# Three-bank ring for the score maxima, a single bank for the attention output, and a retimed slot schedule with an earlier row scatter

A Trainium2 kernel in raw Bass, reviewed for correctness before it was run.

## The reference

~~~python
import numpy as np
import jax
import jax.numpy as jnp
def _softmax(x, axis=-1):
    return jax.nn.softmax(x, axis=axis)
def _gelu(x):
    return jax.nn.gelu(x, approximate=True)
def _silu(x):
    return jax.nn.silu(x)
def _sigmoid(x):
    return jax.nn.sigmoid(x)
def _layernorm(x, axis=-1, eps=1e-05):
    m = jnp.mean(x, axis=axis, keepdims=True)
    v = jnp.var(x, axis=axis, keepdims=True)
    return (x - m) / jnp.sqrt(v + eps)
def _scatter_add(tgt, idx, src, axis=0):
    return tgt.at[idx].add(src)
def _segment_sum(src, seg, n):
    return jax.ops.segment_sum(src, seg, n)
kernel_name = 'mk_adaln_d1_jaxref_r8_e9f245'
def setup_inputs(seed: int=0):
    np.random.seed(seed)
    _w = jnp.asarray
    def _L0_attn_setup():
        import jax, jax.numpy as jnp
        import numpy as np
        B, T, D, H = (2, 256, 128, 16)
        DH = D // H
        key = jax.random.key(seed)
        k1, k2, k3 = jax.random.split(key, 3)
        x = jax.random.normal(k1, (B, T, D), dtype=jnp.float32)
        Wqkv = jax.random.normal(k2, (D, 3 * D), dtype=jnp.float32) * (1.0 / np.sqrt(D))
        Wproj = jax.random.normal(k3, (D, D), dtype=jnp.float32) * (1.0 / np.sqrt(D))
        return {'x': x, 'Wqkv': Wqkv, 'Wproj': Wproj}
    _L0_attn_in = _L0_attn_setup()
    def _L0_ffn_setup():
        import jax, jax.numpy as jnp
        import numpy as np
        B, T, D, DFF, E = (4, 256, 128, 512, 8)
        key = jax.random.key(seed)
        ks = jax.random.split(key, 4)
        s_in = 1.0 / np.sqrt(D)
        s_ff = 1.0 / np.sqrt(DFF)
        return {'x': jax.random.normal(ks[0], (B, T, D), dtype=jnp.float32), 'gate_W': jax.random.normal(ks[1], (D, E), dtype=jnp.float32) * s_in, 'gate_b': jnp.zeros((E,), dtype=jnp.float32), 'W1': jax.random.normal(ks[2], (E, D, DFF), dtype=jnp.float32) * s_in, 'b1': jnp.zeros((E, DFF), dtype=jnp.float32), 'W2': jax.random.normal(ks[3], (E, DFF, D), dtype=jnp.float32) * s_ff, 'b2': jnp.zeros((E, D), dtype=jnp.float32)}
    _L0_ffn_in = _L0_ffn_setup()
    _L0_c = _w((lambda *s: np.random.randn(*s).astype(np.float32) * 0.05)(16, 128))
    _L0_wmod = _w((lambda *s: np.random.randn(*s).astype(np.float32) * 0.05)(128, 6 * 128) * 128 ** (-0.5))
    _d = {'L0_attn_x': _L0_attn_in['x'], 'L0_attn_Wqkv': _L0_attn_in['Wqkv'], 'L0_attn_Wproj': _L0_attn_in['Wproj'], 'L0_ffn_gate_W': _L0_ffn_in['gate_W'], 'L0_ffn_gate_b': _L0_ffn_in['gate_b'], 'L0_ffn_W1': _L0_ffn_in['W1'], 'L0_ffn_b1': _L0_ffn_in['b1'], 'L0_ffn_W2': _L0_ffn_in['W2'], 'L0_ffn_b2': _L0_ffn_in['b2'], 'L0_c': _L0_c, 'L0_wmod': _L0_wmod}
    _x0 = _d['L0_attn_x']
    _d['L0_attn_x'] = jax.random.normal(jax.random.fold_in(jax.random.key(seed), 1), (16, 512, 128), dtype=_x0.dtype)
    del _x0
    return _d
def reference(L0_attn_x, L0_attn_Wqkv, L0_attn_Wproj, L0_ffn_gate_W, L0_ffn_gate_b, L0_ffn_W1, L0_ffn_b1, L0_ffn_W2, L0_ffn_b2, L0_c, L0_wmod):
    def _L0_attn_ref(x, Wqkv, Wproj):
        import jax, jax.numpy as jnp
        import numpy as np
        B, T, D, H = (2, 256, 128, 16)
        DH = D // H
        Bx, Tx, C = x.shape
        qkv = x @ Wqkv
        q, k, v = jnp.split(qkv, 3, axis=-1)
        def rs(t):
            return t.reshape(Bx, Tx, H, DH).transpose(0, 2, 1, 3)
        q, k, v = (rs(q), rs(k), rs(v))
        scale = 1.0 / jnp.sqrt(jnp.asarray(DH, dtype=x.dtype))
        att = jnp.einsum('bhqd,bhkd->bhqk', q, k) * scale
        causal = jnp.tril(jnp.ones((Tx, Tx), dtype=bool))
        att = jnp.where(causal[None, None, :, :], att, jnp.asarray(-jnp.inf, dtype=att.dtype))
        att = jax.nn.softmax(att, axis=-1)
        out = jnp.einsum('bhqk,bhkd->bhqd', att, v)
        out = out.transpose(0, 2, 1, 3).reshape(Bx, Tx, C)
        return out @ Wproj
    def _L0_ffn_ref(x, gate_W, gate_b, W1, b1, W2, b2):
        import jax, jax.numpy as jnp
        import numpy as np
        B, T, D, DFF, E = (4, 256, 128, 512, 8)
        b, t, d = x.shape
        num_experts = gate_W.shape[-1]
        logits = jnp.einsum('btd,de->bte', x, gate_W) + gate_b
        top1 = jnp.argmax(logits, axis=-1).reshape(-1)
        flat_x = x.reshape(b * t, d)
        out = jnp.zeros_like(flat_x)
        for e in range(num_experts):
            mask = (top1 == e).astype(x.dtype)[:, None]
            h = jax.nn.gelu(flat_x * mask @ W1[e] + b1[e], approximate=False)
            out = out + (h @ W2[e] + b2[e]) * mask
        return out.reshape(b, t, d)
    x = L0_attn_x
    mod = (_silu(L0_c) @ L0_wmod).reshape(L0_c.shape[0], 6, 1, -1)
    sa, ca, ga, sb, cb, gb = (mod[:, 0], mod[:, 1], mod[:, 2], mod[:, 3], mod[:, 4], mod[:, 5])
    ga = (2 * (ga >= 0) - 1) * jnp.maximum(jnp.abs(ga), 0.25)
    gb = (2 * (gb >= 0) - 1) * jnp.maximum(jnp.abs(gb), 0.25)
    h = _layernorm(x, axis=-1) * (1 + ca) + sa
    x = x + ga * _L0_attn_ref(h, L0_attn_Wqkv, L0_attn_Wproj)
    h = _layernorm(x, axis=-1) * (1 + cb) + sb
    x = x + gb * _L0_ffn_ref(h, L0_ffn_gate_W, L0_ffn_gate_b, L0_ffn_W1, L0_ffn_b1, L0_ffn_W2, L0_ffn_b2)
    return x
_drawn_inputs = setup_inputs
def setup_inputs(seed=0):
    import zlib
    import numpy as np
    out = dict(_drawn_inputs(seed))
    spreads = {'L0_ffn_gate_b': (0.0, 0.1), 'L0_ffn_b1': (0.0, 0.483), 'L0_ffn_b2': (0.0, 0.333)}
    factors = {}
    for name, (base, spread) in spreads.items():
        noise = np.random.default_rng([zlib.crc32(name.encode()), seed]).standard_normal(out[name].shape)
        drawn = base * np.exp(spread * noise) if base else spread * noise
        out[name] = jnp.asarray(drawn.astype(out[name].dtype))
    for name, factor in factors.items():
        out[name] = (out[name] * factor).astype(out[name].dtype)
    return out
~~~

## The kernel before

This version passed the check below.

Parts that the change does not touch are left out, as marked.

~~~python
from contextlib import ExitStack
import concourse.bass as bass
from concourse import mybir
ALU = mybir.AluOpType
ACT = mybir.ActivationFunctionType
F32 = mybir.dt.float32
BF16 = mybir.dt.bfloat16
I32 = mybir.dt.int32
U32 = mybir.dt.uint32
AX_X = mybir.AxisListType.X
P = 128
PARTS = 3
MAX_ROW = 96
NEG = -1e30
BANK = 512
EPS = 1e-5
SLOTS = 40
GROUP_SLOTS = 10
PE_XT, PE_Q, PE_K, PE_V = 3, 7, 11, 13
PE_AT, PE_PROJ, PE_H2T, PE_LOGIT, PE_LOGIT_T, PE_RANK, PE_MAX_T = 16, 19, 27, 30, 33, 37, 35
PV_SLOTS = (3, 5, 7, 9)
def sn_units_at(q):
    return range(min(SLOTS, 5 * q // 4), min(SLOTS, 5 * (q + 1) // 4))
def block_kernel(nc, x, Wqkv, Wproj, gate_W, gate_b, W1, b1, W2, b2, c, wmod, out):
    NB, T, D = x.shape
    E = gate_W.shape[1]
    DFF = W1.shape[2]
    H = 16
    DH = D // H
    NT = T // P
    NG = H // 4
    N = NB * T
    SCALE = float(DH) ** -0.5
    ROWS = PARTS * PARTS * DH
    CAP = N + P
    SPARE = E * CAP
    RW = 388
    IDX = 3 * D
    TILES = N // P + E
    FC = DFF // P
    RING = 4
    NO_TOKEN = float(2 * N)
    assert T == BANK and D == P and NT == 4 and NG == 4 and NB % 2 == 0 and NB >= 6 and TILES % RING == 0
    parts_d = nc.dram_tensor("parts_d", [2, PARTS, DH, H, T], BF16).ap()
    mod_d = nc.dram_tensor("mod_d", [NB, 4, D], F32).ap()
    rows_d = nc.dram_tensor("rows_d", [E * CAP + P, RW], F32).ap()
    b1_d = nc.dram_tensor("b1_d", [PARTS, E * DFF], BF16).ap()
    b2_d = nc.dram_tensor("b2_d", [PARTS, E * D], BF16).ap()
    ctx = ExitStack()
    with ctx:
        def sb(name, shape, dt=F32):
            return ctx.enter_context(nc.sbuf_tensor(name, shape, dt))
        def psum(name, shape, dt=F32):
            return ctx.enter_context(nc.psum_tensor(name, shape, dt))
        def sem(name):
            return ctx.enter_context(nc.semaphore(name))
        sn_ps = psum("sn_ps", [P, 2, BANK])
        st_ps = psum("st_ps", [P, 2, BANK])
        pv_ps = psum("pv_ps", [P, 2, BANK])
        m0_ps = psum("m0_ps", [P, BANK])
        m1_ps = psum("m1_ps", [P, BANK])
        ident = sb("ident", [P, P])
        ident_b = sb("ident_b", [P, P], BF16)
        causal = sb("causal", [P, P], BF16)
        before = sb("before", [P, P], BF16)
        ones_b = sb("ones_b", [P, P], BF16)
        wqkv = sb("wqkv", [P, 3 * D])
        wproj = sb("wproj", [P, D])
        gate_w = sb("gate_w", [P, 32])
        gate_bias = sb("gate_bias", [P, E])
        rank_of_e = sb("rank_of_e", [P, E])
# ... lines 72 to 85 left out
        NBIAS = (E * DFF + E * D) // P
# ... lines 87 to 149 left out
        t_e_i = sb("t_e_i", [1, TILES], I32)
        base_i = sb("base_i", [1, E], I32)
        pad = sb("pad", [P, RW])
        stack_f = qst[0][:, :, :].rearrange("p h t -> p (h t)").bitcast(F32)
        stack_g = qst[1][:, :, :].rearrange("p h t -> p (h t)").bitcast(F32)
        rows = [stack_f[:, i * RW:(i + 1) * RW] for i in range(RING)]
        h2T_b = [stack_f[:, 2048 + i * P:2048 + (i + 1) * P] for i in range(2)]
        y_b = [stack_f[:, 2560 + i * D:2560 + (i + 1) * D] for i in range(RING)]
        ygb = [stack_f[:, 3200 + i * D:3200 + (i + 1) * D] for i in range(2)]
        hg = [stack_g[:, i * DFF:(i + 1) * DFF] for i in range(2)]
        hgT = [stack_g[:, 1024 + i * DFF:1024 + (i + 1) * DFF] for i in range(2)]
        idx_u = sb("idx_u", [P, RING], U32)
        h_ps, gT_ps, y_ps = sn_ps, st_ps, pv_ps
        hT_ps = [m0_ps, m1_ps]
        w2 = kst[0][:, :, :].rearrange("p h t -> p (h t)").bitcast(F32)[:, 0:E * FC * D]
        bias_rows = probs[0][:, :, :].rearrange("p u t -> p (u t)").bitcast(BF16)
        b1p = bias_rows[0:PARTS, 0:E * DFF]
        b2p = bias_rows[0:PARTS, E * DFF:E * (DFF + D)]
        names = """passed const_done ident_done gate_w_zero w_loaded c_loaded c_exp_done silu_done cT_ready cT_done
            modps_ready modn_done modT_ready modT_done modout_done mod_stored bias_loaded bias_step
            bias_stored bias_rows_loaded stacks_zero stacks_ones vaug_ones pv_zero setup_dve
            pad_done wffn_loaded""".split()
        names += """x_loaded ln1_stat ln1_mv rstd1_add rstd1_done xhat_done xT_ready hT_done qk_ready qk_copied
            r1_done qm_done ql_done v_ready v_copied""".split()
        names += """sn_ready sn_read rmax_done neg_hi neg_rest neg_mid neg_done maxT_ready neg_copied
# ... lines 175 to 182 left out
        S = {n: sem(n) for n in names}
# ... lines 184 to 188 left out
        def after(eng, name, per, b, k):
# ... lines 190 to 193 left out
            eng.wait_ge(s, v)
        def stand(eng):
            eng.sem_inc(S["passed"], 1)
        def after_scatter(eng, b, par):
            after(eng, scattered[par], 32, b - par, 64)
        STACK_DMAS = 4
# ... lines 200 to 209 left out
        def _(sp):
            sp.dma_start(c_in[:, :], c).then_inc(S["c_loaded"], 16)
            sp.dma_start(wmod_sb[:, :], wmod).then_inc(S["c_loaded"], 16)
            sp.dma_start(xin[:, 0, :, :], x[0].rearrange("(t p) d -> p t d", p=P)).then_inc(S["x_loaded"], 16)
            sp.wait_ge(S["gate_w_zero"], 1)
# ... lines 215 to 229 left out
            sp.wait_ge(S["mod_stored"], 16)
            def step(s, p, qkv, mx, soft, close):
                b = s
                if not isinstance(s, int) or s + 1 < NB:
# ... lines 234 to 287 left out
            sp.dma_start(w2.rearrange("p (e c d) -> p e c d", e=E, c=FC),
                         W2.rearrange("e (c p) d -> p e c d", p=P)).then_inc(S["wffn_loaded"], 16)
            sp.wait_ge(S["pv_ready"], NG * NB)
            sp.wait_ge(S["bias_stored"], 32)
            sp.dma_start(b1p, b1_d).then_inc(S["bias_rows_loaded"], 16)
            sp.dma_start(b2p, b2_d).then_inc(S["bias_rows_loaded"], 16)
            sp.wait_ge(S["tab_done"], 1)
            for i in range(2):
                after_scatter(sp, NB - 2 + i, i)
            for e in range(E):
                row = sp.value_load(base_i[0:1, e:e + 1], min_val=0, max_val=SPARE - P)
                sp.dma_start(rows_d[bass.ds(row, P), :], pad[:, :]).then_inc(S["pads_stored"], 16)
            sp.dma_start(rows_d[SPARE:SPARE + P, :], pad[:, :]).then_inc(S["pads_stored"], 16)
            sp.wait_ge(S["pads_stored"], 16 * (E + 1))
            def load(k, r, n):
                if not (isinstance(n, int) and n == 0):
                    after(sp, out_stored[r], 16, n - 1, 16)
                row = sp.value_load(t_row_i[0:1, bass.ds(k, 1)], min_val=0, max_val=SPARE)
                sp.dma_start(rows[r], rows_d[bass.ds(row, P), :]).then_inc(row_loaded[r], 16)
            for r in range(RING):
                load(r, r, 0)
# ... lines 309 to 312 left out
        def _(pool):
# ... lines 314 to 327 left out
            g.memset(ones_b[:, :], 1.0).then_inc(S["const_done"], 1)
            g.memset(ones3[:, :], 1.0).then_inc(S["const_done"], 1)
            g.memset(eps[:, :], EPS).then_inc(S["const_done"], 1)
            g.memset(half[:, :], -0.5).then_inc(S["const_done"], 1)
# ... lines 332 to 345 left out
            for i in range(2):
                g.memset(pack[i][:, :, IDX:RW], 0.0).then_inc(S["ident_done"], 1)
                pool.wait_ge(S["ident_done"], 6 + i)
                g.iota(pack[i][:, :, IDX:IDX + 1], pattern=[[P, NT], [0, 1]], base=(i - 2) * T, channel_multiplier=1,
# ... lines 350 to 353 left out
            for i in range(2):
                g.memset(vaug[i][:, :, :, DH:DH + 1], 1.0).then_inc(S["vaug_ones"], 1)
            pool.wait_ge(S["const_done"], 16)
            def rstd(mv, var, r, add, done, b):
# ... lines 358 to 368 left out
            def mask(b, pair):
# ... lines 370 to 372 left out
                for blocks, n in ((v[:, 0:4:2, 0:P], (2, 1)),
# ... lines 374 to 376 left out
                    last = g.affine_select(out=blocks, in_=blocks, compare_op=ALU.is_ge, fill=0.0, base=0,
                                           pattern=pat, channel_multiplier=-1)
                last.then_inc(S["masked"], 1)
            def step(s, p, qkv, mx, soft, close):
                for q in range(SLOTS):
# ... lines 382 to 387 left out
                    if close and q == 2:
# ... lines 389 to 395 left out
                        col = pack[1 - p][:, :, IDX:IDX + 1]
                        g.tensor_scalar(col, col, float(2 * T), None, op0=ALU.add).then_inc(S["idx_moved"], 1)
                    if qkv and q == 9:
                        if not (isinstance(s, int) and s == 0):
                            pass
                        split(s, 0)
                    if qkv and q == 12:
                        split_last(s, 0)
                    if qkv and q == 13:
                        split(s, 1)
                    if qkv and q == 15:
                        split_last(s, 1)
                    if close and q == 22:
                        after(pool, "ln2_mv", NT, s - 3, NT)
                        after(pool, "xhat2_done", NT, s - 4, NT)
                        rstd(mv2, var2, rstd2, "rstd2_add", "rstd2_done", s - 3)
                    if close and q == 24:
                        b = s - 3
                        mb = modb[:, 1 - p, :, :]
                        after(pool, "xhat2_done", NT, b, NT)
                        g.tensor_tensor(h2m[:, :, :], xhat2[:, :, :],
                                        mb[:, 1, :].unsqueeze(1).to_broadcast([P, NT, D]), op=ALU.mult)\
                            .then_inc(S["h2m_done"], 1)
                        after(pool, "h2m_done", 1, b, 1)
                        g.tensor_tensor(pack[1 - p][:, :, 0:D], h2m[:, :, :],
                                        mb[:, 2, :].unsqueeze(1).to_broadcast([P, NT, D]), op=ALU.add)\
                            .then_inc(S["h2_done"], 1)
                if soft:
                    mask(s - 2, 7)
                if close:
                    b = s - 3
                    after(pool, "pos_u_done", 1, b, 1)
                    after(pool, "x1_done", 1, b, 1)
                    after(pool, "h2_done", 1, b, 1)
                    after(pool, "idx_moved", 1, b, 1)
                    stand(pool)
                    for t in range(NT):
                        g.indirect_dma_start(
                            out=rows_d, out_offset=bass.IndirectOffsetOnAxis(ap=pos_u[:, 1 - p, t:t + 1], axis=0),
                            in_=pack[1 - p][:, t, :], in_offset=None, bounds_check=E * CAP - 1, oob_is_err=False)\
                            .then_inc(scattered[1 - p], 16)
            steps(pool, step)
            def store(k, r, n):
                after(pool, row_loaded[r], 16, n, 16)
                stand(pool)
                g.tensor_copy(idx_u[:, r:r + 1], rows[r][:, IDX:IDX + 1]).then_inc(S["idx_done"], 1)
                pool.wait_ge(S["idx_done"], k + 1)
                pool.wait_ge(S["y_done"], k + 1)
                stand(pool)
                g.indirect_dma_start(
                    out=out.rearrange("b t d -> (b t) d"),
                    out_offset=bass.IndirectOffsetOnAxis(ap=idx_u[:, r:r + 1], axis=0),
                    in_=y_b[r], in_offset=None, bounds_check=N - 1, oob_is_err=False).then_inc(out_stored[r], 16)
            with pool.Fori(0, TILES // RING) as n:
                for r in range(RING):
# ... lines 451 to 454 left out
        def _(act):
# ... lines 456 to 458 left out
            act.wait_ge(S["modT_done"], 2)
            def copy_out(dst, src, name):
                a.activation(dst, src, ACT.Copy).then_inc(S[name], 1)
            def exp(b, q):
                gr = q // GROUP_SLOTS
                if q % GROUP_SLOTS == 0:
                    after(act, "pv_ready", NG, b, gr - 1)
                after(act, "st_ready", SLOTS, b, q + 1)
                a.activation(probs[gr % 2][:, q % GROUP_SLOTS, :], st_ps[:, q % 2, :], ACT.Exp, scale=SCALE)\
                    .then_inc(S["exp_done"], 1)
            def pv_copy(b, gr):
                after(act, "pv_ready", NG, b, gr + 1)
                after(act, "pvT_ready", NG, b, gr - 1)
                copy_out(pvs[:, gr % 2, :], pv_ps[:, gr % 2, :], "pv_copied")
            def step(s, p, qkv, mx, soft, close):
                for q in range(SLOTS):
                    if close and q == 0:
                        pv_copy(s - 3, 2)
                    if close and q == 10:
                        pv_copy(s - 3, 3)
                    if soft and q == 20:
                        pv_copy(s - 2, 0)
                    if soft and q == 30:
                        pv_copy(s - 2, 1)
                    if qkv and q == PE_XT + 1:
                        after(act, "xT_ready", 1, s, 1)
                        after(act, "v_ready", 1, s - 2, 1)
                        a.activation(hT[:, p, :], m0_ps[:, :], ACT.Identity, bias=modT[:, 0, bass.ds(s, 1)],
                                     scale=modT[:, 1, bass.ds(s, 1)]).then_inc(S["hT_done"], 1)
                    for i, at in ((0, PE_Q + 1), (1, PE_K + 1)):
                        if qkv and q == at:
# ... lines 490 to 519 left out
            def gelu(k, r):
                act.wait_ge(S["hB_ready"], k + 1)
                if not (isinstance(k, int) and k < 2):
                    after(act, "gT_ready", 1, k, -1)
                a.activation(hg[r], h_ps[:, r, :], ACT.Gelu).then_inc(S["gelu_done"], 1)
            gelu(0, 0)
            gelu(1, 1)
# ... lines 527 to 529 left out
        @block.tensor
        def _(pe):
            t_ = nc.tensor
            def mm(o, l, r, start=True, stop=True):
                return t_.matmul(o, l, r, start=start, stop=stop, skip_group_check=True)
            pe.wait_ge(S["const_done"], 16)
            pe.wait_ge(S["silu_done"], 1)
            t_.transpose(m0_ps[:, 0:NB], c_silu[:, :], ident[0:NB, 0:NB]).then_inc(S["cT_ready"], 1)
            pe.wait_ge(S["cT_done"], 1)
            mm(m0_ps[0:NB, :], c_T[:, :], wmod_sb[:, 0:BANK])
            mm(m1_ps[0:NB, 0:6 * D - BANK], c_T[:, :], wmod_sb[:, BANK:6 * D]).then_inc(S["modps_ready"], 1)
            for i in range(6):
                last = mm(pv_ps[:, 0, i * NB:(i + 1) * NB], wmod_sb[:, i * D:(i + 1) * D], c_T[:, :])
            last.then_inc(S["modT_ready"], 1)
            pe.wait_ge(S["modn_done"], 2)
            pe.wait_ge(S["modT_done"], 2)
            pe.wait_ge(S["w_loaded"], 64)
            pe.wait_ge(S["stacks_zero"], 8)
            pe.wait_ge(S["stacks_ones"], 2)
            pe.wait_ge(S["vaug_ones"], 2)
            pe.wait_ge(S["pv_zero"], 1)
            def sn_unit(b, par, u):
                gr, pair, k = u // GROUP_SLOTS, u // 5, u % 5
                if u % GROUP_SLOTS == 0:
                    after(pe, stack_loaded[gr], 16 * STACK_DMAS, b, 16 * STACK_DMAS)
                after(pe, "sn_read", SLOTS, b, u - 1)
                o = sn_ps[:, u % 2, :]
                parts = {0: [(0, 3, 0)], 1: [(0, 0, 0), (0, 2, P)], 2: [(1, 3, 0)], 3: [(1, 0, 0), (1, 2, P)],
                         4: [(0, 1, 0), (1, 1, 2 * P)]}[k]
                for hd, t, col in parts:
                    h = 2 * pair + hd
                    mm(o[:, col:col + (t + 1) * P], qst[par][0:ROWS, h, t * P:(t + 1) * P],
                       kst[par][0:ROWS, h, 0:(t + 1) * P], stop=False)
                    last = mm(o[:, col + t * P:col + (t + 1) * P], ident_b[:, :], causal[:, :], start=False)
                last.then_inc(S["sn_ready"], 1)
            def st_unit(b, par, u):
                pair, k = u // 5, u % 5
                if u == 0:
                    after(pe, "max_loaded", 16, b, 16)
                after(pe, "exp_done", SLOTS, b, u - 1)
                o = st_ps[:, u % 2, :]
                parts = {0: [(0, 0, 0)], 1: [(0, 3, 0), (0, 1, P)], 2: [(1, 0, 0)], 3: [(1, 3, 0), (1, 1, P)],
                         4: [(0, 2, 0), (1, 2, 2 * P)]}[k]
                for hd, t, col in parts:
                    h = 2 * pair + hd
                    last = mm(o[:, col:col + T - t * P], kst[par][:, h, t * P:(t + 1) * P],
                              qst[par][:, h, t * P:T])
                last.then_inc(S["st_ready"], 1)
            def pv(b, par, gr, j):
                if j == 0:
                    after(pe, "masked", H // 2, b, 2 * gr + 2)
                    after(pe, "pv_copied", NG, b, gr - 1)
                    after(pe, "v_copied", 1, b, 1)
                for hd in range(4):
                    base_u, X = 5 * (hd // 2), hd % 2
                    u, col = {0: (2 * X, 0), 1: (2 * X + 1, P), 2: (4, 2 * P * X), 3: (2 * X + 1, 0)}[j]
                    last = mm(pv_ps[32 * hd:32 * hd + DH + 1, gr % 2, j * P:T], vaug[par][:, j, 4 * gr + hd, :],
                              probs[gr % 2][:, base_u + u, col:col + T - j * P], start=j == 0, stop=j == NT - 1)
                if j == NT - 1:
                    last.then_inc(S["pv_ready"], 1)
            def pv_transpose(b, gr):
                after(pe, "pv_copied", NG, b, gr + 1)
                for t in range(NT):
                    last = t_.transpose(m1_ps[:, t * P:(t + 1) * P], pvs[:, gr % 2, t * P:(t + 1) * P], ident[:, :])
                last.then_inc(S["pvT_ready"], 1)
            def four_transposes(ps, src, name):
                for t in range(NT):
                    last = t_.transpose(ps[:, t * P:(t + 1) * P], src[:, t, :], ident[:, :])
                last.then_inc(S[name], 1)
            def step(s, p, qkv, mx, soft, close):
                for q in range(SLOTS):
                    if close and q == 1:
# ... lines 602 to 620 left out
                    for i, at in ((0, PE_Q), (1, PE_K)):
                        if qkv and q == at:
                            after(pe, "hT_done", 1, s, 1)
                            after(pe, "qk_copied", 4, s, 2 * i)
                            mm(m0_ps[:, :], wqkv[:, i * D:(i + 1) * D], hT[:, p, :]).then_inc(S["qk_ready"], 1)
                    if mx and q == PE_V:
                        after(pe, "hT_done", 1, s - 1, 1)
                        after(pe, "neg_copied", 1, s - 2, 1)
                        after(pe, "pvn_done", NG, s - 3, NG)
                        for t in range(NT):
                            last = mm(m1_ps[:, t * P:(t + 1) * P], hT[:, 1 - p, t * P:(t + 1) * P],
                                      wqkv[:, 2 * D:3 * D])
                        last.then_inc(S["v_ready"], 1)
                    if mx and q == PE_MAX_T:
                        after(pe, "neg_done", 1, s - 1, 1)
# ... lines 636 to 638 left out
                        for t in range(NT):
                            last = t_.transpose(
                                m1_ps[0:PARTS * H, :].bitcast(BF16)[:, t * P:(t + 1) * P],
                                neg_parts[:, t, :, :].rearrange("p i h -> p (i h)"), ident_b[:, :])
                        last.then_inc(S["maxT_ready"], 1)
                    if close:
                        b = s - 3
# ... lines 646 to 652 left out
                        if q == PE_PROJ:
                            after(pe, "aT_copied", 1, b, 1)
                            after(pe, "wpg_done", 1, b, 1)
                            for t in range(NT):
                                last = mm(m0_ps[:, t * P:(t + 1) * P], attnT[:, t * P:(t + 1) * P], wpg[:, :])
                            last.then_inc(S["proj_ready"], 1)
                        if q == PE_H2T:
                            after(pe, "x1_done", 1, b, 1)
                            after(pe, "h2_done", 1, b, 1)
                            four_transposes(m0_ps, pack[1 - p][:, :, 0:D], "h2T_ready")
                        if q == PE_LOGIT:
                            after(pe, "h2T_copied", 1, b, 1)
                            for t in range(NT):
                                last = mm(m0_ps[32 * t:32 * t + 32, 0:P], gate_w[:, :], h2T[:, t * P:(t + 1) * P])
                            last.then_inc(S["lgT_ready"], 1)
                        if q == PE_LOGIT_T:
                            after(pe, "lgT_copied", 1, b, 1)
                            t_.transpose(m0_ps[:, 0:P], logitT[:, :], ident[:, :]).then_inc(S["lg_ready"], 1)
                        if q == PE_RANK:
                            after(pe, "onehot_done", 1, b, 1)
                            after(pe, "lg_read", 1, b, 1)
                            for t in range(NT + 1):
# ... lines 675 to 677 left out
                                if t < NT:
                                    last = mm(o, before[:, :], onehot[:, t, :], start=t == 0)
                            last.then_inc(S["rank_ready"], 1)
                    if mx:
                        for u in sn_units_at(q):
# ... lines 683 to 696 left out
            def load_expert(k):
                return pe.value_load(t_e_i[0:1, bass.ds(k, 1)], min_val=0, max_val=E - 1)
            def up(k, r4, n):
                r = r4 % 2
                after(pe, row_loaded[r4], 16, n, 16)
                if not (isinstance(k, int) and k < 2):
                    after(pe, "hB_ready", 1, k, -1)
                    after(pe, "tB_copied", 1, k, -1)
                t_.transpose(hT_ps[r][:, 0:P], rows[r4][:, 0:D], ident[:, :]).then_inc(S["tB_ready"], 1)
                e = load_expert(k)
                if not (isinstance(k, int) and k < 2):
                    after(pe, "gelu_done", 1, k, -1)
                mm(h_ps[:, r, :], ones3[:, :], b1p[:, bass.ds(e * DFF, DFF)], stop=False)
                after(pe, "tB_copied", 1, k, 1)
                mm(h_ps[:, r, :], h2T_b[r], w1[:, bass.ds(e * DFF, DFF)], start=False).then_inc(S["hB_ready"], 1)
            def down(k, r):
                after(pe, "gelu_done", 1, k, 1)
                if not (isinstance(k, int) and k < 2):
                    after(pe, "gT_copied", 1, k, -1)
                for f in range(FC):
                    last = t_.transpose(gT_ps[:, r, f * P:(f + 1) * P], hg[r][:, f * P:(f + 1) * P], ident[:, :])
                last.then_inc(S["gT_ready"], 1)
                e = load_expert(k)
                if not (isinstance(k, int) and k < 2):
                    after(pe, "ygb_done", 1, k, -1)
                mm(y_ps[:, r, 0:D], ones3[:, :], b2p[:, bass.ds(e * D, D)], stop=False)
                after(pe, "gT_copied", 1, k, 1)
                for f in range(FC):
                    last = mm(y_ps[:, r, 0:D], hgT[r][:, f * P:(f + 1) * P],
                              w2[:, bass.ds(e * (FC * D) + f * D, D)], start=False, stop=f == FC - 1)
                last.then_inc(S["yB_ready"], 1)
            up(0, 0, 0)
            for k in range(3):
                up(k + 1, k + 1, 0)
                down(k, k % 2)
            with pe.Fori(1, TILES // RING) as n:
                for r in range(RING):
                    up(RING * n + r, r, n)
                    down(RING * n + r - 1, (r + 1) % 2)
            down(TILES - 1, 1)
        @block.vector
        def _(dve):
# ... lines 739 to 746 left out
            dve.wait_ge(S["c_loaded"], 32)
            v.tensor_scalar(c_exp[:, :], c_exp[:, :], 1.0, None, op0=ALU.add).then_inc(S["setup_dve"], 1)
            dve.wait_ge(S["setup_dve"], 1)
            v.reciprocal(c_exp[:, :], c_exp[:, :]).then_inc(S["setup_dve"], 1)
            dve.wait_ge(S["setup_dve"], 2)
            v.tensor_tensor(c_silu[:, :], c_in[:, :], c_exp[:, :], op=ALU.mult).then_inc(S["silu_done"], 1)
            dve.wait_ge(S["cT_ready"], 1)
            v.tensor_copy(c_T[:, :], m0_ps[:, 0:NB]).then_inc(S["cT_done"], 1)
            dve.wait_ge(S["modps_ready"], 1)
            flat = mod_n[:, :, :].rearrange("b s d -> b (s d)")
            v.tensor_copy(flat[:, 0:BANK], m0_ps[0:NB, :]).then_inc(S["modn_done"], 1)
            v.tensor_copy(flat[:, BANK:6 * D], m1_ps[0:NB, 0:6 * D - BANK]).then_inc(S["modn_done"], 1)
            dve.wait_ge(S["modT_ready"], 1)
            v.tensor_copy(modT[:, :, :].rearrange("p s b -> p (s b)"), pv_ps[:, 0, 0:6 * NB])\
                .then_inc(S["modT_done"], 1)
            dve.wait_ge(S["modT_done"], 1)
            v.tensor_scalar(modT[:, 1, :], modT[:, 1, :], 1.0, None, op0=ALU.add).then_inc(S["modT_done"], 1)
            v.memset(pv_ps[:, :, :], 0.0).then_inc(S["pv_zero"], 1)
            dve.wait_ge(S["modn_done"], 2)
            n0 = 2
            for src, dst in ((2, 0), (5, 3)):
                v.tensor_scalar(mod_t0[:, :], mod_n[:, src, :], 0.0, 2.0, op0=ALU.is_ge, op1=ALU.mult)\
                    .then_inc(S["setup_dve"], 1)
                v.scalar_tensor_tensor(out=mod_t1[:, :], in0=mod_n[:, src, :], scalar=-1.0, in1=mod_n[:, src, :],
                                       op0=ALU.mult, op1=ALU.max).then_inc(S["setup_dve"], 1)
                n0 += 2
                dve.wait_ge(S["setup_dve"], n0)
                v.tensor_scalar(mod_t1[:, :], mod_t1[:, :], 0.25, None, op0=ALU.max).then_inc(S["setup_dve"], 1)
                n0 += 1
                dve.wait_ge(S["setup_dve"], n0)
                v.scalar_tensor_tensor(out=mod_out[:, dst, :], in0=mod_t0[:, :], scalar=-1.0, in1=mod_t1[:, :],
                                       op0=ALU.add, op1=ALU.mult).then_inc(S["setup_dve"], 1)
                n0 += 1
                dve.wait_ge(S["setup_dve"], n0)
            v.tensor_scalar(mod_out[:, 1, :], mod_n[:, 4, :], 1.0, None, op0=ALU.add).then_inc(S["setup_dve"], 1)
            v.tensor_copy(mod_out[:, 2, :], mod_n[:, 3, :]).then_inc(S["setup_dve"], 1)
            dve.wait_ge(S["setup_dve"], n0 + 2)
# ... lines 784 to 803 left out
            def normalise(dst, src, mv, r, name):
                for t in range(NT):
                    v.tensor_scalar(dst[:, t, :], src(t), mv[:, t, 0:1], r[:, t:t + 1],
                                    op0=ALU.subtract, op1=ALU.mult).then_inc(S[name], 1)
            def divide(b, gr):
                after(dve, "pvT_ready", NG, b, gr + 1)
                m = m1_ps[:, :].rearrange("p (t h d) -> p t h d", t=NT, h=4)
                v.reciprocal(rsum[:, :, :], m[:, :, :, DH]).then_inc(S["rsum_done"], 1)
                after(dve, "rsum_done", NG, b, gr + 1)
                if gr == 0:
# ... lines 814 to 817 left out
            def row_maxima(b):
# ... lines 819 to 825 left out
                v.tensor_reduce(by_head[:, 1, :, :], bmax[:, :, 4, :].rearrange("p a (x k) -> p a x k", x=2),
                                axis=AX_X, op=ALU.max).then_inc(S["rmax_done"], 1)
                v.tensor_copy(by_head[:, 0, :, :], bmax[:, :, 1:5:2, 0]).then_inc(S["rmax_done"], 1)
                after(dve, "rmax_done", 4, b, 4)
# ... lines 830 to 832 left out
                v.scalar_tensor_tensor(out=neg_r[:, :, :], in0=rmax[:, :, :], scalar=-1.0, in1=neg_parts[:, :, 0, :],
                                       op0=ALU.mult, op1=ALU.subtract).then_inc(S["neg_rest"], 1)
                after(dve, "neg_rest", 1, b, 1)
                v.tensor_copy(neg_parts[:, :, 1, :], neg_r[:, :, :]).then_inc(S["neg_mid"], 1)
# ... lines 837 to 839 left out
            def choose(b):
# ... lines 841 to 844 left out
                after(dve, "lg_read", 1, b, 1)
                v.tensor_reduce(lmax[:, :], logit[:, :, :], axis=AX_X, op=ALU.max).then_inc(S["lmax_done"], 1)
                after(dve, "lmax_done", 1, b, 1)
                v.tensor_tensor(first[:, :, :], logit[:, :, :], lmax[:, :].unsqueeze(2).to_broadcast([P, NT, E]),
                                op=ALU.is_ge).then_inc(S["first_done"], 1)
                after(dve, "first_done", 2, b, 1)
                v.tensor_tensor(first[:, :, :], first[:, :, :], rank_of_e[:, :].unsqueeze(1).to_broadcast([P, NT, E]),
                                op=ALU.mult).then_inc(S["first_done"], 1)
                after(dve, "first_done", 2, b, 2)
                v.tensor_reduce(fmax[:, :], first[:, :, :], axis=AX_X, op=ALU.max).then_inc(S["fmax_done"], 1)
                after(dve, "fmax_done", 1, b, 1)
                after(dve, "rank_ready", 1, b - 1, 1)
                v.tensor_tensor(onehot[:, :, :], rank_of_e[:, :].unsqueeze(1).to_broadcast([P, NT, E]),
                                fmax[:, :].unsqueeze(2).to_broadcast([P, NT, E]), op=ALU.is_equal)\
                    .then_inc(S["onehot_done"], 1)
            def place(b, par):
                after(dve, "rank_ready", 1, b, 1)
                m = m0_ps[:, 0:(NT + 1) * E].rearrange("p (t e) -> p t e", t=NT + 1)
# ... lines 863 to 866 left out
                v.tensor_tensor(base[:, :], m[:, NT, :], base[:, :], op=ALU.add).then_inc(S["base_done"], 1)
                v.tensor_tensor(posm[:, :, :], posm[:, :, :], onehot[:, :, :], op=ALU.mult).then_inc(S["posm_sel"], 1)
                after(dve, "posm_sel", 1, b, 1)
                v.tensor_reduce(pos[:, :], posm[:, :, :], axis=AX_X, op=ALU.add).then_inc(S["pos_done"], 1)
                after(dve, "pos_done", 1, b, 1)
                after_scatter(dve, b - 2, par)
                v.tensor_copy(pos_u[:, par, :], pos[:, :]).then_inc(S["pos_u_done"], 1)
            def step(s, p, qkv, mx, soft, close):
                b = s - 3
                xs = lambda t: xin[:, p, t, :]
                x1s = lambda t: pack[1 - p][:, t, D:2 * D]
                for q in range(SLOTS):
# ... lines 879 to 898 left out
                    if close and q == PE_PROJ + 1:
# ... lines 900 to 902 left out
                        v.tensor_tensor(pack[1 - p][:, :, D:2 * D], m0_ps[:, :].rearrange("p (t d) -> p t d", t=NT),
                                        xres[:, 1 - p, :, :], op=ALU.add).then_inc(S["x1_done"], 1)
                        after(dve, "x1_done", 1, b, 1)
                        after(dve, "rstd2_add", 1, b - 1, 1)
                        layer_stats(x1s, stats2, mv2, "ln2_stat", "ln2_mv", b)
                    if close and q == PE_PROJ + 4:
                        after(dve, "rstd2_done", 1, b, 1)
                        after(dve, "h2m_done", 1, b - 1, 1)
                        normalise(xhat2, x1s, mv2, rstd2, "xhat2_done")
                    if mx:
                        for u in sn_units_at(q):
                            after(dve, "sn_ready", SLOTS, s - 1, u + 1)
                            v.tensor_reduce(bmax[:, u // 5, u % 5, :],
                                            sn_ps[:, u % 2, :].rearrange("p (k n) -> p k n", k=4),
                                            axis=AX_X, op=ALU.max).then_inc(S["sn_read"], 1)
                    if mx and q == 32:
                        row_maxima(s - 1)
                    if close and q == PE_LOGIT_T + 1:
                        choose(b)
                    if close and q == PE_RANK + 1:
                        place(b, 1 - p)
            steps(dve, step)
            dve.wait_ge(S["base_done"], NB)
            dve.wait_ge(S["const_done"], 16)
            n = [0]
            def link(ins):
# ... lines 929 to 952 left out
            def tile_in(k, r):
                dve.wait_ge(S["tB_ready"], k + 1)
                if not (isinstance(k, int) and k < 2):
                    after(dve, "hB_ready", 1, k, -1)
                v.tensor_copy(h2T_b[r], hT_ps[r][:, 0:P]).then_inc(S["tB_copied"], 1)
            def tile_out(k, r4):
                r = r4 % 2
                dve.wait_ge(S["gT_ready"], k + 1)
                if not (isinstance(k, int) and k < 2):
                    after(dve, "yB_ready", 1, k, -1)
                v.tensor_copy(hgT[r], gT_ps[:, r, :]).then_inc(S["gT_copied"], 1)
            def tile_close(k, r4, nn):
                r = r4 % 2
                dve.wait_ge(S["yB_ready"], k + 1)
                after(dve, row_loaded[r4], 16, nn, 16)
                v.tensor_tensor(ygb[r], y_ps[:, r, 0:D], rows[r4][:, 2 * D:3 * D], op=ALU.mult)\
                    .then_inc(S["ygb_done"], 1)
                dve.wait_ge(S["ygb_done"], k + 1)
                if not (isinstance(nn, int) and nn == 0):
                    after(dve, out_stored[r4], 16, nn - 1, 16)
                v.tensor_tensor(y_b[r4], ygb[r], rows[r4][:, D:2 * D], op=ALU.add).then_inc(S["y_done"], 1)
            tile_in(0, 0)
            for k in range(3):
                tile_in(k + 1, (k + 1) % 2)
                tile_out(k, k)
                if k >= 1:
                    tile_close(k - 1, k - 1, 0)
            with dve.Fori(1, TILES // RING) as nn:
# ... lines 981 to 988 left out
_INS = ["L0_attn_x", "L0_attn_Wqkv", "L0_attn_Wproj", "L0_ffn_gate_W", "L0_ffn_gate_b", "L0_ffn_W1", "L0_ffn_b1",
        "L0_ffn_W2", "L0_ffn_b2", "L0_c", "L0_wmod"]
def kernel(**inputs):
# ... lines 992 to 997 left out
    for name in _INS:
        a = _np.ascontiguousarray(inputs[name])
        arrays[f"in_{name}_dram"] = a
        args.append(nc.dram_tensor(f"in_{name}_dram", a.shape, _mybir.dt.from_np(a.dtype), kind="ExternalInput").ap())
    shape = inputs["L0_attn_x"].shape
    args.append(nc.dram_tensor("out_0_dram", shape, F32, kind="ExternalOutput").ap())
# ... lines 1004 to 1007 left out
~~~

## The change

The eight PSUM banks are shared out anew. The causal score units that feed the row maxima rotate over three banks, so TensorE can run further ahead of VectorE's reductions, and the probability-times-V accumulator keeps one bank. The expert phase takes its second output bank from the third score bank. The slots of the closing chain (attention transpose, projection, second layernorm, gate, ranks) move earlier, and the row scatter on GpSimd is issued inside the step, two slots after the rank matmuls, rather than at the step's end.

~~~diff
--- before.py
+++ after.py
@@ -15,10 +15,10 @@
 BANK = 512
 EPS = 1e-5
 SLOTS = 40
 GROUP_SLOTS = 10
-PE_XT, PE_Q, PE_K, PE_V = 3, 7, 11, 13
-PE_AT, PE_PROJ, PE_H2T, PE_LOGIT, PE_LOGIT_T, PE_RANK, PE_MAX_T = 16, 19, 27, 30, 33, 37, 35
+PE_XT, PE_Q, PE_K, PE_V = 4, 7, 11, 13
+PE_AT, PE_PROJ, PE_H2T, PE_LOGIT, PE_LOGIT_T, PE_RANK, PE_MAX_T = 15, 17, 24, 26, 28, 32, 36
 PV_SLOTS = (3, 5, 7, 9)
 def sn_units_at(q):
     return range(min(SLOTS, 5 * q // 4), min(SLOTS, 5 * (q + 1) // 4))
 def block_kernel(nc, x, Wqkv, Wproj, gate_W, gate_b, W1, b1, W2, b2, c, wmod, out):
@@ -53,11 +53,11 @@
         def psum(name, shape, dt=F32):
             return ctx.enter_context(nc.psum_tensor(name, shape, dt))
         def sem(name):
             return ctx.enter_context(nc.semaphore(name))
-        sn_ps = psum("sn_ps", [P, 2, BANK])
+        sn_ps = psum("sn_ps", [P, 3, BANK])
         st_ps = psum("st_ps", [P, 2, BANK])
-        pv_ps = psum("pv_ps", [P, 2, BANK])
+        pv_ps = psum("pv_ps", [P, BANK])
         m0_ps = psum("m0_ps", [P, BANK])
         m1_ps = psum("m1_ps", [P, BANK])
         ident = sb("ident", [P, P])
         ident_b = sb("ident_b", [P, P], BF16)
@@ -158,9 +158,10 @@
         ygb = [stack_f[:, 3200 + i * D:3200 + (i + 1) * D] for i in range(2)]
         hg = [stack_g[:, i * DFF:(i + 1) * DFF] for i in range(2)]
         hgT = [stack_g[:, 1024 + i * DFF:1024 + (i + 1) * DFF] for i in range(2)]
         idx_u = sb("idx_u", [P, RING], U32)
-        h_ps, gT_ps, y_ps = sn_ps, st_ps, pv_ps
+        h_ps, gT_ps = sn_ps, st_ps
+        y_ps = [sn_ps[:, 2, :], pv_ps[:, :]]
         hT_ps = [m0_ps, m1_ps]
         w2 = kst[0][:, :, :].rearrange("p h t -> p (h t)").bitcast(F32)[:, 0:E * FC * D]
         bias_rows = probs[0][:, :, :].rearrange("p u t -> p (u t)").bitcast(BF16)
         b1p = bias_rows[0:PARTS, 0:E * DFF]
@@ -404,13 +405,13 @@
                     if qkv and q == 13:
                         split(s, 1)
                     if qkv and q == 15:
                         split_last(s, 1)
-                    if close and q == 22:
+                    if close and q == PE_PROJ + 2:
                         after(pool, "ln2_mv", NT, s - 3, NT)
                         after(pool, "xhat2_done", NT, s - 4, NT)
                         rstd(mv2, var2, rstd2, "rstd2_add", "rstd2_done", s - 3)
-                    if close and q == 24:
+                    if close and q == PE_PROJ + 4:
                         b = s - 3
                         mb = modb[:, 1 - p, :, :]
                         after(pool, "xhat2_done", NT, b, NT)
                         g.tensor_tensor(h2m[:, :, :], xhat2[:, :, :],
@@ -419,22 +420,22 @@
                         after(pool, "h2m_done", 1, b, 1)
                         g.tensor_tensor(pack[1 - p][:, :, 0:D], h2m[:, :, :],
                                         mb[:, 2, :].unsqueeze(1).to_broadcast([P, NT, D]), op=ALU.add)\
                             .then_inc(S["h2_done"], 1)
+                    if close and q == PE_RANK + 2:
+                        b = s - 3
+                        after(pool, "pos_u_done", 1, b, 1)
+                        after(pool, "x1_done", 1, b, 1)
+                        after(pool, "h2_done", 1, b, 1)
+                        after(pool, "idx_moved", 1, b, 1)
+                        stand(pool)
+                        for t in range(NT):
+                            g.indirect_dma_start(
+                                out=rows_d, out_offset=bass.IndirectOffsetOnAxis(ap=pos_u[:, 1 - p, t:t + 1], axis=0),
+                                in_=pack[1 - p][:, t, :], in_offset=None, bounds_check=E * CAP - 1, oob_is_err=False)\
+                                .then_inc(scattered[1 - p], 16)
                 if soft:
                     mask(s - 2, 7)
-                if close:
-                    b = s - 3
-                    after(pool, "pos_u_done", 1, b, 1)
-                    after(pool, "x1_done", 1, b, 1)
-                    after(pool, "h2_done", 1, b, 1)
-                    after(pool, "idx_moved", 1, b, 1)
-                    stand(pool)
-                    for t in range(NT):
-                        g.indirect_dma_start(
-                            out=rows_d, out_offset=bass.IndirectOffsetOnAxis(ap=pos_u[:, 1 - p, t:t + 1], axis=0),
-                            in_=pack[1 - p][:, t, :], in_offset=None, bounds_check=E * CAP - 1, oob_is_err=False)\
-                            .then_inc(scattered[1 - p], 16)
             steps(pool, step)
             def store(k, r, n):
                 after(pool, row_loaded[r], 16, n, 16)
                 stand(pool)
@@ -468,9 +469,9 @@
                     .then_inc(S["exp_done"], 1)
             def pv_copy(b, gr):
                 after(act, "pv_ready", NG, b, gr + 1)
                 after(act, "pvT_ready", NG, b, gr - 1)
-                copy_out(pvs[:, gr % 2, :], pv_ps[:, gr % 2, :], "pv_copied")
+                copy_out(pvs[:, gr % 2, :], pv_ps[:, :], "pv_copied")
             def step(s, p, qkv, mx, soft, close):
                 for q in range(SLOTS):
                     if close and q == 0:
                         pv_copy(s - 3, 2)
@@ -538,9 +539,9 @@
             pe.wait_ge(S["cT_done"], 1)
             mm(m0_ps[0:NB, :], c_T[:, :], wmod_sb[:, 0:BANK])
             mm(m1_ps[0:NB, 0:6 * D - BANK], c_T[:, :], wmod_sb[:, BANK:6 * D]).then_inc(S["modps_ready"], 1)
             for i in range(6):
-                last = mm(pv_ps[:, 0, i * NB:(i + 1) * NB], wmod_sb[:, i * D:(i + 1) * D], c_T[:, :])
+                last = mm(pv_ps[:, i * NB:(i + 1) * NB], wmod_sb[:, i * D:(i + 1) * D], c_T[:, :])
             last.then_inc(S["modT_ready"], 1)
             pe.wait_ge(S["modn_done"], 2)
             pe.wait_ge(S["modT_done"], 2)
             pe.wait_ge(S["w_loaded"], 64)
@@ -551,10 +552,10 @@
             def sn_unit(b, par, u):
                 gr, pair, k = u // GROUP_SLOTS, u // 5, u % 5
                 if u % GROUP_SLOTS == 0:
                     after(pe, stack_loaded[gr], 16 * STACK_DMAS, b, 16 * STACK_DMAS)
-                after(pe, "sn_read", SLOTS, b, u - 1)
-                o = sn_ps[:, u % 2, :]
+                after(pe, "sn_read", SLOTS, b, max(u - 2, 0))
+                o = sn_ps[:, u % 3, :]
                 parts = {0: [(0, 3, 0)], 1: [(0, 0, 0), (0, 2, P)], 2: [(1, 3, 0)], 3: [(1, 0, 0), (1, 2, P)],
                          4: [(0, 1, 0), (1, 1, 2 * P)]}[k]
                 for hd, t, col in parts:
                     h = 2 * pair + hd
@@ -577,14 +578,14 @@
                 last.then_inc(S["st_ready"], 1)
             def pv(b, par, gr, j):
                 if j == 0:
                     after(pe, "masked", H // 2, b, 2 * gr + 2)
-                    after(pe, "pv_copied", NG, b, gr - 1)
+                    after(pe, "pv_copied", NG, b, gr)
                     after(pe, "v_copied", 1, b, 1)
                 for hd in range(4):
                     base_u, X = 5 * (hd // 2), hd % 2
                     u, col = {0: (2 * X, 0), 1: (2 * X + 1, P), 2: (4, 2 * P * X), 3: (2 * X + 1, 0)}[j]
-                    last = mm(pv_ps[32 * hd:32 * hd + DH + 1, gr % 2, j * P:T], vaug[par][:, j, 4 * gr + hd, :],
+                    last = mm(pv_ps[32 * hd:32 * hd + DH + 1, j * P:T], vaug[par][:, j, 4 * gr + hd, :],
                               probs[gr % 2][:, base_u + u, col:col + T - j * P], start=j == 0, stop=j == NT - 1)
                 if j == NT - 1:
                     last.then_inc(S["pv_ready"], 1)
             def pv_transpose(b, gr):
@@ -718,12 +719,12 @@
                 last.then_inc(S["gT_ready"], 1)
                 e = load_expert(k)
                 if not (isinstance(k, int) and k < 2):
                     after(pe, "ygb_done", 1, k, -1)
-                mm(y_ps[:, r, 0:D], ones3[:, :], b2p[:, bass.ds(e * D, D)], stop=False)
+                mm(y_ps[r][:, 0:D], ones3[:, :], b2p[:, bass.ds(e * D, D)], stop=False)
                 after(pe, "gT_copied", 1, k, 1)
                 for f in range(FC):
-                    last = mm(y_ps[:, r, 0:D], hgT[r][:, f * P:(f + 1) * P],
+                    last = mm(y_ps[r][:, 0:D], hgT[r][:, f * P:(f + 1) * P],
                               w2[:, bass.ds(e * (FC * D) + f * D, D)], start=False, stop=f == FC - 1)
                 last.then_inc(S["yB_ready"], 1)
             up(0, 0, 0)
             for k in range(3):
@@ -756,13 +757,13 @@
             flat = mod_n[:, :, :].rearrange("b s d -> b (s d)")
             v.tensor_copy(flat[:, 0:BANK], m0_ps[0:NB, :]).then_inc(S["modn_done"], 1)
             v.tensor_copy(flat[:, BANK:6 * D], m1_ps[0:NB, 0:6 * D - BANK]).then_inc(S["modn_done"], 1)
             dve.wait_ge(S["modT_ready"], 1)
-            v.tensor_copy(modT[:, :, :].rearrange("p s b -> p (s b)"), pv_ps[:, 0, 0:6 * NB])\
+            v.tensor_copy(modT[:, :, :].rearrange("p s b -> p (s b)"), pv_ps[:, 0:6 * NB])\
                 .then_inc(S["modT_done"], 1)
             dve.wait_ge(S["modT_done"], 1)
             v.tensor_scalar(modT[:, 1, :], modT[:, 1, :], 1.0, None, op0=ALU.add).then_inc(S["modT_done"], 1)
-            v.memset(pv_ps[:, :, :], 0.0).then_inc(S["pv_zero"], 1)
+            v.memset(pv_ps[:, :], 0.0).then_inc(S["pv_zero"], 1)
             dve.wait_ge(S["modn_done"], 2)
             n0 = 2
             for src, dst in ((2, 0), (5, 3)):
                 v.tensor_scalar(mod_t0[:, :], mod_n[:, src, :], 0.0, 2.0, op0=ALU.is_ge, op1=ALU.mult)\
@@ -912,9 +913,9 @@
                     if mx:
                         for u in sn_units_at(q):
                             after(dve, "sn_ready", SLOTS, s - 1, u + 1)
                             v.tensor_reduce(bmax[:, u // 5, u % 5, :],
-                                            sn_ps[:, u % 2, :].rearrange("p (k n) -> p k n", k=4),
+                                            sn_ps[:, u % 3, :].rearrange("p (k n) -> p k n", k=4),
                                             axis=AX_X, op=ALU.max).then_inc(S["sn_read"], 1)
                     if mx and q == 32:
                         row_maxima(s - 1)
                     if close and q == PE_LOGIT_T + 1:
@@ -964,9 +965,9 @@
             def tile_close(k, r4, nn):
                 r = r4 % 2
                 dve.wait_ge(S["yB_ready"], k + 1)
                 after(dve, row_loaded[r4], 16, nn, 16)
-                v.tensor_tensor(ygb[r], y_ps[:, r, 0:D], rows[r4][:, 2 * D:3 * D], op=ALU.mult)\
+                v.tensor_tensor(ygb[r], y_ps[r][:, 0:D], rows[r4][:, 2 * D:3 * D], op=ALU.mult)\
                     .then_inc(S["ygb_done"], 1)
                 dve.wait_ge(S["ygb_done"], k + 1)
                 if not (isinstance(nn, int) and nn == 0):
                     after(dve, out_stored[r4], 16, nn - 1, 16)
~~~

## The check

The check is the build for the chip, then a run in the instruction-level simulator with its race detector on. The run must end, and the outputs must be finite and agree with the reference within bounds. The ways it can end:

A. it passes
B. a data race: two accesses to the same memory (SBUF, PSUM or DRAM) that nothing orders, a PSUM bank conflict among them
C. a semaphore race: a wait that different increments can meet, or an increment or clear that is not ordered with a wait and can change what the wait sees
D. deadlock or hang: instructions wait on each other for ever, whether the build finds the cycle, the simulator stops, or the run times out
E. NaN or inf turns up in an output or on the way
F. wrong values: finite, but they differ from the reference by more than the check allows
G. a read of memory that was never written or still holds another tile's data, or an access out of bounds
H. the build refuses the kernel: no space, an operand or instruction that the hardware rules do not allow, or a check of the builder such as low-precision accumulation
I. the chip stops the program with an error

## The review, before the run

**Bank budget.** `sn_ps` has 3 banks, `st_ps` 2, and `pv_ps`, `m0_ps` and `m1_ps` 1 each. That makes 8, which fills PSUM exactly as before.

**Score ring.** PE writes `sn_ps[:, u % 3, :]` and VectorE reduces the same `u % 3`, so both sides moved together. The danger is the batch seam, because 40 is not a multiple of 3.
- Unit 39 sits in bank 0, and so does unit 0 of the next batch.
- The wait is `after(pe, "sn_read", SLOTS, b, max(u - 2, 0))`. Units 0, 1 and 2 therefore wait for 40b, meaning every read of the previous batch, which covers units 39, 37 and 38.
- Unit 3 waits for 40b+1, which is the read of unit 0. In general unit u waits for the read of u-3.
- A bare `u - 2` would have let unit 0 overwrite unit 39; the `max` closes that.
- Every unit fills 512 columns for each `k`, so the third bank is never read unwritten.

**Single PV bank.** `pv` now waits for `pv_copied` >= 4b+gr, so every earlier group has been copied out.
- ACT copies group 0 at slot 20, group 1 at 30, group 2 at slot 0 of the next step and group 3 at slot 10.
- With `PV_SLOTS` starting at 3, the next group's first matmul falls three slots after each copy.
- ACT's copy needs only the earlier group's `pv_ready`, so no cycle forms.
- Group 0 of batch b waits for 4b, which is group 3 of batch b-1.
- Rows 17 to 31 of each quadrant still hold the setup `memset`, which precedes `pv_zero`. A start matmul clears written bits, not data.

**Expert phase.** `y_ps[0]` is `sn_ps` bank 2, while `h_ps` uses only banks 0 and 1 (`r = r4 % 2`). `y_ps[1]` is `pv_ps`.
- Reuse is guarded by `ygb_done` >= k-1, which is tile k-2 on the same bank.
- The first use of bank 2 follows PE's wait on `neg_done` for the last batch, hence after the reductions. The first use of `pv_ps` follows the last `pv_transpose`, which waits for `pv_copied`.

**Slot order on shared banks.** `m0_ps` keeps its order XT 4, Q 7, K 11, AT 15, PROJ 17, H2T 24, LOGIT 26, LOGIT_T 28, RANK 32. RANK and MAX_T swap, but they use different banks (`m0_ps` and `m1_ps`). The visible hand-offs wait on semaphores, not on slots.

**Deadlock trace of the closing chain.**
- PROJ (PE 17) leads to x1 and statistics (DVE 18), then `rstd` (Pool 19).
- `normalise` (DVE 21) leads to h2 (Pool 21), then H2T (PE 24).
- LOGIT_T (PE 28) leads to `choose` (DVE 29), then RANK (PE 32).
- `place` (DVE 33) leads to the scatter (Pool 34).
- Each edge goes forward in slots or stays within one in a safe order. PE's sn units at 29 to 31 need only DVE reads that are not behind RANK.
- Masks 6 and 7 now stand behind the scatter on Pool. They are needed only by PV group 3 at slot 3 of the next step, and nothing before the scatter depends on them.

**Scatter.** It keeps all four waits (`pos_u_done`, `x1_done`, `h2_done`, `idx_moved`), and those semaphores, not its old position, order it after the visible writes of `pack`. `pos_u` reuse still goes through `after_scatter(dve, b - 2, par)`. Each parity counts 4 × 16 = 64 per batch, against waits of 32·(b-par)+64.

**Indices and shapes.** Every visible use of `pv_ps` dropped its middle index, and `y_ps[r][:, 0:D]` slices an access pattern as `rows[r]` already does. Numerics do not change.

**Least trusted place.** The gaps AT to PROJ, H2T to LOGIT and LOGIT to LOGIT_T are now two slots. The copies between them lie in lines left out. If one stood three slots after its producer, PE and ACT could block each other. The visible consumers directly behind a PE slot (XT, Q, K, PROJ, LOGIT_T, RANK) all use `+ 1`, which fits.

Chances: A 90%, B 3%, C 0.5%, D 4%, E 0.3%, F 1%, G 0.5%, H 0.5%, I 0.2%.

Forecast: A.

## The result

The version passed the check.

## Which parts matter

Each of these was run through the same check:

- the change without its part at lines 19 to 59 (from `PE_XT, PE_Q, PE_K, PE_V = 3, 7, 11, 13`) of the kernel before: was refused by the build ("IndexError: index 2 for dimension 1 is out of range [0, 2) for [128, 2, 512]. Note bass does not support negative indexing. /   line 1005, in kernel: block_kernel(nc, *args) /   line 163, in block_kernel: y_ps = [sn_ps[:, 2, :], pv_ps[:, :]]")
- the change without its part at lines 423 to 542 (from `if soft:`) of the kernel before: was refused by the build ("IndexError: too many indices for AP: access pattern is 2-dimensional, but 3 were indexed /   line 520, in _: steps(act, step) /   line 204, in steps: step(s, s % 2, s < NB, 1 <= s <= NB, s >= 2, s >= 3)")
- the change without its part at lines 764 to 968 (from `v.memset(pv_ps[:, :, :], 0.0).then_inc(S["pv_zero"], 1)`) of the kernel before: was refused by the build ("IndexError: too many indices for AP: access pattern is 2-dimensional, but 3 were indexed /   line 1005, in kernel: block_kernel(nc, *args) /   line 738, in block_kernel: @block.vector")

## Why

The full version ran to the end, and the race detector, deadlock check and comparison with the reference all came out clean. The three runs with a part left out were all refused at build with an IndexError. They show that the shape edits must go in together. None of them reached the simulator, so none tests a wait or a slot number.

**Score ring.** PE writes `o = sn_ps[:, u % 3, :]` and VectorE reduces `sn_ps[:, u % 3, :]`. The wait is `after(pe, "sn_read", SLOTS, b, max(u - 2, 0))`. Unit 3 returns to bank 0 and waits for 40b+1, the read of unit 0. Unit u waits for the read of u-3.
- With `max(u - 3, 0)`, unit 3 would wait only for 40b and could write bank 0 while VectorE still reads unit 0 (not run).
- With `u % 2` kept on VectorE alone, unit 2 would be reduced from bank 0 instead of bank 2 (not run).
- At the seam, unit 39 and unit 0 of the next batch share bank 0, and the floor makes unit 0 wait for 40b.

**Single PV bank.** `after(pe, "pv_copied", NG, b, gr)` holds the first matmul of a group until every earlier group has been copied by ACT. The old `gr - 1` would leave the preceding group uncopied as far as this wait goes. Whether the transposes in the lines left out would still order it is not settled, and it was not run.

DH is 128 // 16 = 8, so each head writes 9 rows of its quadrant. Rows 9 to 31 keep the zeros of `v.memset(pv_ps[:, :], 0.0)`. PE waits for `pv_zero` before the steps begin. At j = 0 each head starts over all columns 0 to T in its own quadrant, so no head clears another's bits.

**Expert outputs.** `y_ps = [sn_ps[:, 2, :], pv_ps[:, :]]` stays clear of `h_ps`, which takes banks 0 and 1 through `r = r4 % 2`. Before the first `down`, PE has passed `after(pe, row_loaded[r4], 16, n, 16)`. SP issues those loads after `tab_done` and after the waits on the last scatters. Later tiles on the same bank wait for `ygb_done`.

**Slots.** The closing chain goes forward: PROJ at 17, statistics at 18, `rstd` at 19, `normalise` and h2 at 21, H2T at 24, LOGIT_T at 28, `choose` at 29, RANK at 32, `place` at 33, scatter at 34.

A smaller H2T shows the limit. Suppose it were 20 in a step with both `mx` and `close`. In PE's code order the H2T wait for `h2_done` would stand before score unit 25, which also belongs to slot 20. On VectorE the reduction of unit 25 stands before `normalise` in slot 21. PE would wait for h2, Pool's h2 for `normalise`, and VectorE for unit 25 from PE. That is a cycle (not run). At 24 unit 25 is already issued.

**Scatter.** It kept its four waits. Each parity adds 4 × 16 = 64 per batch, and 32·(NB-2)+64 = 512 = 8 × 64 matches SP's last wait for NB = 16. Adding the new block without removing the old one would double those increments. No run tests this: the part that removes the old block starts at `if soft:`, just where the new block goes in, so it appears to hold both, and the run without it stopped at an index in that same part.

**Not settled.** The evidence does not show how much slack each slot has, which waits are redundant, or whether the retiming is faster.

## On a chip

No chip run is shown, so the gain in speed and the behaviour under real engine timing stay open. The page "PSUM — Partial Sum Buffer" of the Trainium skill says that two engines on one bank and 32-partition quadrant at once raise an error and can corrupt data, reads against reads included. By the visible code the ring and the PV bank are kept apart by semaphores, but part of the users of the shared `m0_ps` and `m1_ps` are in lines left out.

## The review in hindsight

The forecast was right. The deciding steps were the count at the batch seam (unit 39 and unit 0 both in bank 0), the `pv_copied` count for one bank, and the slot-by-slot trace of the closing chain.

Four statements were looser than the code.
- "Rows 17 to 31 of each quadrant" is an arithmetic slip. DH is 8, so rows 9 to 31 rely on the `memset`. The conclusion does not change.
- "A bare `u - 2` would have let unit 0 overwrite unit 39" overlooks PE's wait on `neg_done` at `PE_MAX_T` in the step before. `neg_done` belongs to maxima that include unit 39, so that wait probably ordered the two already. The review used this same wait for the expert phase.
- "Masks 6 and 7 now stand behind the scatter": only `mask(s - 2, 7)` is visible there, and the place of mask 6 is in lines left out.
- "ACT's copy needs only the earlier group's `pv_ready`" leaves out `after(act, "pvT_ready", NG, b, gr - 1)`, by which the copy also waits for PE's transposes of the group two back. The pass shows that no cycle formed through it.

The least trusted place, the two-slot gaps, was a fair choice because the copies between them are not visible. The pass shows that they fit.

## What to carry to other kernels

When a ring of buffers changes depth, recompute the wait as "read of unit u minus depth", check that writer and reader use the same modulus, and count the seam where the number of units is not a multiple of the depth. When slots of an in-order schedule move earlier, list what each engine must issue before the awaited result and check that no wait now stands before it. Runs with parts left out that stop at a shape error prove only that the shape edits belong together.
